# A change to a kernel

A Trainium2 kernel in raw Bass. Each change is traced through the code before it is run; then its result is given, and at the end why.

## The inputs

From the reference program:

~~~python
kernel_name = 'mk_decoder_postln_d1_seqx_r8_88cdb5'
~~~

The reference program's inputs, by name, type and shape:

~~~text
x: float32 [8, 256, 128]
ctx_1024: float32 [8, 512, 128]
L0_attn_ln_gamma: float32 [128]
L0_attn_ln_beta: float32 [128]
L0_attn_w_qkv: float32 [128, 3072]
L0_attn_w_out: float32 [1024, 128]
L0_attn_log_temp: float32 [1]
L0_xattn_Wq: float32 [128, 128]
L0_xattn_bq: float32 [128]
L0_xattn_Wk: float32 [128, 128]
L0_xattn_bk: float32 [128]
L0_xattn_Wv: float32 [128, 128]
L0_xattn_bv: float32 [128]
L0_xattn_ln_gamma: float32 [128]
L0_xattn_ln_beta: float32 [128]
L0_ffn_W1: float32 [512, 128]
L0_ffn_b1: float32 [512]
L0_ffn_W2: float32 [128, 512]
L0_ffn_b2: float32 [128]
~~~

## The kernel

This version passes the check below. Parts that the changes do not touch are left out, as marked.

~~~python
from contextlib import ExitStack
import numpy as np
import concourse.bass as bass
from concourse import mybir
F32, BF16 = mybir.dt.float32, mybir.dt.bfloat16
I16, U16, I32 = mybir.dt.int16, mybir.dt.uint16, mybir.dt.int32
ALU = mybir.AluOpType
ACT = mybir.ActivationFunctionType
AX = mybir.AxisListType
P = 128
B, N, D = 8, 256, 128
S = 512
HEADS, DH = 16, 64
# ... lines 14 to 18 left out
UNIT = 1024
BANK = 512
# ... lines 21 to 33 left out
def head_of(g, pos):
    return 4 * g + 2 * (pos % 2) + pos // 2
def decoder_layer(nc, x, ctx_in, at_g, at_b, w_qkv, w_out, log_temp, x_wq, x_bq, x_wk, x_bk, x_wv,
# ... lines 37 to 39 left out
    with ctx:
# ... lines 41 to 55 left out
        ps = ctx.enter_context(nc.psum_tensor("ps", [P, 8, BANK], F32))
        def sem(name):
            if name not in sems:
                sems[name] = ctx.enter_context(nc.semaphore(name))
            return sems[name]
# ... lines 61 to 69 left out
        gram = at(8, [B, D + 1], F32)
        cs_col = gram[:, :, D]
        xm = at(28, [B, D], F32)
        xbv_rows = at(32, [D], BF16)[0:3 * B]
        xw_n = at(62.5, [3, D], F32)
        w_qkv_i = at(64, [3 * INNER], I16)
        hT_i = at(84, [TOK], I16)
        diag6 = at(88, [6, P], F32)
# ... lines 78 to 80 left out
        abs_t = at(160, [3, UNIT], BF16)
        run_max = at(168, [3, UNIT], BF16)
# ... lines 83 to 129 left out
        ident = sb("ident", [P, P])
# ... lines 131 to 141 left out
        bv_sel = bv_fine[0:B].rearrange("p (b d) -> p b d", d=D)
        fine_ring = [at(184, [2, UNIT], I16), at(188, [2, UNIT], I16),
                     bv_fine[:].bitcast(I16).rearrange("p (u n) -> p u n", n=UNIT)]
        bk_sel = sb("bk_sel", [B, B, D])
        bkv = sb("bkv", [B, 2, D])
# ... lines 147 to 150 left out
        xw_T = sb("xw_T", [P, 2, D])
# ... lines 152 to 193 left out
        QKV_UNITS = 12
# ... lines 195 to 200 left out
        O_RING = 3
# ... lines 202 to 212 left out
        def _(sp):
# ... lines 214 to 219 left out
            sp.dma_start(ctx_sb[:, :, 0:D], ctx_in.rearrange("b (c p) d -> p (b c) d", p=P)).then_inc(sem("ctx_loaded"), 16)
            qk_g = qk.rearrange("p b g s n -> p (b g) s n")
            t_g = t_fine.rearrange("p b g j n -> p (b g) j n")
            def stage_group(phase, grp, slot):
                sp.wait_ge(sem(f"dots_{phase}_unit"), 2 * grp + 2)
                sp.dma_start(stage[:, slot], qk_g[:, grp]).then_inc(sem(f"staged_{phase}{slot}"), 16)
# ... lines 226 to 230 left out
            with sp.Fori(0, B * GROUPS // STAGES - 1) as it:
# ... lines 232 to 273 left out
        def _(pool):
            pl = nc.gpsimd
# ... lines 276 to 280 left out
            pl.memset(ones[:], 1.0)
            pl.memset(ones_b[:], 1.0)
            pl.memset(ones_bf[:], 1.0)
            pl.memset(minus[:], -OFFSET)
            pl.memset(ident[:], 0.0)
            link(pl.memset(mask[:], float(1.0 / np.sqrt(XDH))))
            link(pl.affine_select(out=ident[:], in_=ident[:], compare_op=ALU.not_equal, fill=1.0,
                                  base=0, pattern=[[-1, P]], channel_multiplier=1))
            m3 = mask[:].rearrange("p (h e) -> p h e", h=XHEADS)
            link(pl.affine_select(out=m3, in_=m3, compare_op=ALU.is_ge, fill=0.0, base=0,
                                  pattern=[[-XDH, XHEADS], [0, XDH]], channel_multiplier=1))
            link(pl.affine_select(out=m3, in_=m3, compare_op=ALU.is_ge, fill=0.0, base=XDH - 1,
                                  pattern=[[XDH, XHEADS], [0, XDH]], channel_multiplier=-1))
            pl.memset(col("eps"), EPS)
            pl.memset(col("floor"), FLOOR)
            pl.memset(fine_c[:], FINE)
            pl.memset(s512[:], float(S))
            pl.tensor_scalar(ident_b[:], ident[:], 1.0, 0.0, ALU.mult, ALU.add).then_inc(sem("consts"), 1)
            pl.memset(ctx_sb[:, :, D:D + 1], 1.0).then_inc(sem("ctx_ones"), 1)
            pool.wait_ge(sem("lt_loaded"), 16)
            link(pl.tensor_scalar(col("lt"), lt[:], 88.0, -80.0, ALU.min, ALU.max))
            link(pl.tensor_scalar(k_i[:], col("lt"), float(np.log2(np.e)), 0.0, ALU.mult, ALU.add))
            link(pl.tensor_scalar(col("k"), k_i[:], 1.0, 0.0, ALU.mult, ALU.add))
            hi = 0.693359375
            lo = float(np.log(2.0) - hi)
            link(pl.tensor_scalar(col("khi"), col("k"), -hi, 0.0, ALU.mult, ALU.add))
            link(pl.tensor_tensor(col("r0"), col("lt"), col("khi"), ALU.add))
            link(pl.tensor_scalar(col("klo"), col("k"), -lo, 0.0, ALU.mult, ALU.add))
            link(pl.tensor_tensor(col("r"), col("r0"), col("klo"), ALU.add))
            link(pl.tensor_scalar(col("p"), col("r"), 1.0 / 40320, 1.0 / 5040, ALU.mult, ALU.add))
            for f in (720.0, 120.0, 24.0, 6.0, 2.0, 1.0, 1.0):
                link(pl.tensor_tensor(col("p"), col("p"), col("r"), ALU.mult))
                link(pl.tensor_scalar(col("p"), col("p"), 1.0, 1.0 / f, ALU.mult, ALU.add))
# ... lines 314 to 323 stand in the diff
                link(pl.tensor_scalar(xbv_bf[:, k], rest[:], 1.0, 0.0, ALU.mult, ALU.add))
                ins = pl.tensor_scalar(xbv_parts[:, k], xbv_bf[:, k], 1.0, 0.0, ALU.mult, ALU.add)
                if k < 2:
                    link(ins)
                    link(pl.tensor_tensor(xbv_rest[:], rest[:], xbv_parts[:, k], ALU.subtract))
                    rest = xbv_rest
            ins.then_inc(sem("xbv_parts"), 1)
            pool.sem_inc(sem("fine"), 4)
            def fine_unit(unit):
                grp, u = unit // 2, unit % 2
                slot = grp % FINE_RING
                if u == 0 and grp >= FINE_RING:
                    pool.wait_ge(sem(f"transposed{slot}"), 16 * (grp // FINE_RING))
                pool.wait_ge(sem("row_scale"), unit + 1)
                for pos in range(4):
                    ins = pl.tensor_scalar(fine_ring[slot][:, u, pos * N:(pos + 1) * N],
                                           e_ring[:, unit % 4, pos], r_now[:, unit % 4, pos:pos + 1], FLOOR,
                                           ALU.mult, ALU.add)
                ins.then_inc(sem("fine"), 1)
            for unit in range(B * DOT_UNITS):
                fine_unit(unit)
            def x1_beta(q):
                pool.wait_ge(sem("x1_part"), 4)
                pool.wait_ge(sem("x1_part_act"), 4)
                pl.tensor_tensor(x1b[:, 4 * q:4 * q + 4], x1[:, 4 * q:4 * q + 4],
                                 gb_x[:, 1:2].to_broadcast((P, 4, D)), ALU.add).then_inc(sem("x1b_ready"), 1)
            def gamma_n2(q):
                pool.wait_ge(sem("n2_ready"), q + 1)
                pl.tensor_tensor(t1[:, 4 * q:4 * q + 4], t2[:, 4 * q:4 * q + 4],
                                 gb_x[:, 0:1].to_broadcast((P, 4, D)), ALU.mult).then_inc(sem("n2_scaled"), 1)
            def x2_b2(q):
                pool.wait_ge(sem("x2_ready"), q + 1)
                pool.wait_ge(sem("x2_ready_act"), q + 1)
                pl.tensor_tensor(x2b[:, 4 * q:4 * q + 4], x2[:, 4 * q:4 * q + 4],
# ... lines 358 to 363 left out
            pool.wait_ge(sem("hid_inv"), 1)
            pl.tensor_scalar(hid_i[:, 2], hid[:, 2], col("inv"), 0.0, ALU.mult, ALU.add)\
                .then_inc(sem("hid_i_pool"), 1)
        @block.tensor
        def _(pe):
            te = nc.tensor
            def mm(o_, l_, r_, start=True, stop=True):
                return te.matmul(o_, l_, r_, start=start, stop=stop)
            n_across = [0]
            def across_bf(bank):
                n_across[0] += 1
                pe.wait_ge(sem("diagonals"), n_across[0])
                mm(ps[:, bank, 0:P], ones_bf[:], diag_b[:, 0]).then_inc(sem("across"), 1)
            def across(bank, src, n):
                n_across[0] += 1
                pe.wait_ge(sem("diagonals"), n_across[0])
                for k in range(0, n, 4):
                    m = min(4, n - k)
                    last = mm(ps[:, bank + k // 4, 0:m * P],
                              ones[:], src[:, k:k + m].rearrange("p k n -> p (k n)"))
                last.then_inc(sem("across"), 1)
            pe.wait_ge(sem("consts"), 1)
            across(7, diag6, 2)
            for q in range(4):
                pe.wait_ge(sem("xn_ready"), q + 1)
                pe.wait_ge(sem("xn_act"), q + 1)
                for t in range(4 * q, 4 * q + 4):
                    last = te.transpose(ps[:, t // 4, (t % 4) * P:(t % 4 + 1) * P], xn[:, t], ident[:])
                if q % 2:
# ... lines 393 to 441 stand in the diff
            hT_t = hT_codes.rearrange("p (g k n) -> p g k n", g=GROUPS, k=4)
            def qkv_unit(gi, u, slot):
                for k in range(2):
                    if u < 8:
                        jj, kind, half = u // 4, (u // 2) % 2, u % 2
                        tok = half * UNIT + k * BANK
                        last = mm(ps[:, 2 * slot + k, :], w5[:, kind, gi, jj], hT_codes[:, tok:tok + BANK])
                    else:
                        last = mm(ps[:, 2 * slot + k, :], hT_t[:, gi, u - 8], w_v[:, k * BANK:(k + 1) * BANK])
                return last
            def free_slot(i, u, n, ring, dve, act_sem, dve_sem):
                acts, dves = split(n, dve)
                old = u - ring
                back = 1 if old < 0 else 0
                old %= n
                if old in dves:
                    pe.wait_ge(sem(dve_sem), (i + 1 - back) * len(dves) + rank(old, dves))
                else:
                    pe.wait_ge(sem(act_sem), (i + 1 - back) * len(acts) + rank(old, acts))
            pe.wait_ge(sem("w_codes"), 1)
            pe.wait_ge(sem("hT_codes"), 1)
            first = {1: ("hT_codes", 2), 2: ("w_codes", 2), 8: ("w_codes", 3)}
# ... lines 464 to 469 stand in the diff
                    ctx_work(gi * QKV_UNITS + u)
            pe.sem_inc(sem("dots_max_unit"), 2 * STAGES)
            def kv_main(half):
                mm(ps[:, 6 + half, :], xw_T[:, 0], a1[:, 4 * half:4 * half + 4].rearrange("p b d -> p (b d)"),
                   True, False)
            def kv_bias(half):
                for b in range(4 * half, 4 * half + 4):
                    last = mm(ps[:, 6 + half, (b % 4) * P:(b % 4 + 1) * P], bk_sel[:, b], r2,
                              False, b % 4 == 3)
                last.then_inc(sem("kv_ps"), 1)
            def xm_half(half):
                mm(ps[:, 6 + half, :], xw_n[:, 0], kvm[:, 4 * half:4 * half + 4].rearrange("p b d -> p (b d)"),
                   True, False)
                mm(ps[:, 6 + half, :], ident[:], ident[:].rearrange("p (o d) -> p o d", o=1).to_broadcast((P, 4, D)),
                   False, True).then_inc(sem("xm_ps"), 1)
            def xbv_part(part):
                for b in range(4 * part, 4 * part + 4):
                    last = mm(ps[:, 6, b:b + 1], kvm[:, b], xbq_col[:])
                last.then_inc(sem("xbv_ps"), 1)
            for gi in range(GROUPS):
                for u in range(QKV_UNITS):
                    n = gi * QKV_UNITS + u
                    if n < QKV_RING:
                        free_slot(GROUPS - 1, QKV_UNITS + n, QKV_UNITS, QKV_MAX_RING, QKV_MAX_DVE,
                                  "qkv_max_act", "qkv_max_dve")
                    else:
                        free_slot(gi, u, QKV_UNITS, QKV_RING, QKV_CODE_DVE, "qkv_code_act", "qkv_code_dve")
                    qkv_unit(gi, u, u % QKV_RING).then_inc(sem("qkv_code_unit"), 1)
# ... lines 498 to 523 left out
            def dots_unit(u, slot):
                cq, st = u % 2, stage[:, u // 2]
                for pos in (0, 2, 1, 3):
                    part = slice(DH * (pos // 2), DH * (pos // 2) + DH)
                    last = mm(ps[:, 2 * slot + pos // 2, (pos % 2) * N:(pos % 2 + 1) * N],
                              st[part, pos % 2, cq * P:(cq + 1) * P], st[part, 2 + pos % 2, :])
                return last
            with pe.Fori(0, B) as b:
# ... lines 532 to 539 left out
            te.transpose(ps[0:3 * B, 6, 0:D], xbv_parts[:].rearrange("p k b -> p (k b)"), ident[:])\
                .then_inc(sem("xbv_T_ps"), 1)
            pe.sem_inc(sem("dots_codes_unit"), 2 * STAGES)
            pe.sem_inc(sem("y_ready_u"), 3)
            across_bf(7)
            with pe.Fori(0, B) as b:
# ... lines 546 to 550 left out
            across(0, diag, 1)
# ... lines 552 to 554 left out
            for grp in range(B * GROUPS):
                b, g = grp // GROUPS, grp % GROUPS
                nth = grp // 2
                bank = 2 * (nth % O_RING) + g % 2
                if g % 2 == 0 and nth >= O_RING:
                    pe.wait_ge(sem("o_read"), nth - O_RING + 1)
                pe.wait_ge(sem("t_codes"), grp + 1)
                tc_ = t_codes[grp % 4].rearrange("p (c o m) n -> p c o m n", c=2, o=4)
                for pj in range(2):
                    pair = 2 * g + pj
                    cols = slice(pj * N, (pj + 1) * N)
                    for mc in range(2):
                        mm(ps[:, bank, cols], v_codes[:, 2 * b + mc, pair * P:(pair + 1) * P], minus[:],
                           mc == 0, False)
                    for mc in range(2):
                        for odd in range(2):
                            pos = 2 * odd + pj
                            hd = head_of(g, pos)
                            last = mm(ps[DH * odd:DH * odd + DH, bank, cols],
                                      v_codes[:, 2 * b + mc, hd * DH:(hd + 1) * DH],
                                      tc_[:, :, pos, mc, :], False, mc == 1)
                last.then_inc(sem("av_group"), 1)
                if grp == 6:
                    across(6, diag[:, 1:4], 3)
                if grp == 23:
                    pe.wait_ge(sem("mlp_codes"), 1)
                    b7 = ps[:, 7].bitcast(BF16).rearrange("p (k n) -> p k n", n=P)
                    for k in range(HC):
                        te.transpose(b7[:, k], w1_n[:, k], ident_b[:])
                    for k in range(HC):
                        last = te.transpose(b7[:, 4 + k], w2_n[:, k * P:(k + 1) * P], ident_b[:])
                    last.then_inc(sem("mlp_T_ps"), 1)
# ... lines 587 to 589 left out
            for b in range(B):
                pe.wait_ge(sem("o_codes_odd" if b % 2 else "o_codes"), b // 2 + 1)
                for cq in range(2):
                    t = 2 * b + cq
                    for j in range(8):
                        last = mm(ps[:, t // 4, (t % 4) * P:(t % 4 + 1) * P],
                                  o_codes[:, b, 2, j, cq * P:(cq + 1) * P], w_out_codes[:, j], j == 0, j == 7)
                if b % 2 == 1:
                    last.then_inc(sem("proj_bank"), 1)
            across(4, diag, 1)
            def transpose_x1(q):
                pe.wait_ge(sem("x1_part"), q + 1)
                pe.wait_ge(sem("x1_part_act"), q + 1)
                for t in range(4 * q, 4 * q + 4):
                    last = te.transpose(ps[:, 4 + t // 4, (t % 4) * P:(t % 4 + 1) * P], x1[:, t], ident[:])
                last.then_inc(sem("x1T_ps"), 1)
            def cross_attention(q):
                pe.wait_ge(sem("x1T_ready"), q + 1)
                rows = xbv_again[:, 2 * q:2 * q + 2].rearrange("k b (o d) -> k b o d", o=1)
                mm(ps[:, q].rearrange("p (b o d) -> p b o d", b=2, o=2), ones_b[:],
                   rows.to_broadcast((3, 2, 2, D)), True, False)
                for t in range(4 * q, 4 * q + 4):
                    last = mm(ps[:, t // 4, (t % 4) * P:(t % 4 + 1) * P], x1T[:, t * P:(t + 1) * P],
                              xm_again[:, t // 2], False, t % 4 == 3)
                last.then_inc(sem("att_ps"), 1)
# ... lines 615 to 621 left out
            across(4, diag, 2)
            b67 = ps[:, 6:8].rearrange("p a n -> p (a n)").bitcast(BF16).rearrange("p (k n) -> p k n", n=P)
            for h in range(2):
                pe.wait_ge(sem("x2_codes"), h + 1)
                for t in range(8 * h, 8 * h + 8):
                    last = te.transpose(b67[:, t], x2_c[:, t], ident_b[:])
                last.then_inc(sem("x2T_ps"), 1)
            for u in range(2 * HC):
# ... lines 630 to 633 left out
                    pe.wait_ge(sem("gelu_done"), u - 3)
                for k in range(2):
                    tok = h * UNIT + k * BANK
                    last = mm(ps[:, 2 * (u % 4) + k, :], w1T[:, hc * P:(hc + 1) * P], x2T[:, tok:tok + BANK])
                last.then_inc(sem("hid_ps"), 1)
            across(4, diag, 2)
            pe.wait_ge(sem("hid_codes"), HC)
            for t in range(TILES):
                for k in range(HC):
                    last = mm(ps[:, t // 4, (t % 4) * P:(t % 4 + 1) * P], hid_c[:, k, t * P:(t + 1) * P],
                              w2T[:, k], k == 0, k == HC - 1)
                if t % 4 == 3:
                    last.then_inc(sem("mlp_ps"), 1)
        @block.scalar
        def _(act):
            sc = nc.scalar
            act.dma_start(gbc[:, 0:1], at_g[:, None]).then_inc(sem("gb_loaded"), 16)
            act.dma_start(gbc[:, 1:2], at_b[:, None]).then_inc(sem("gb_loaded"), 16)
            act.dma_start(bkv[:, 0], x_bk[None, :].to_broadcast((B, D))).then_inc(sem("bkv_loaded"), 16)
            act.dma_start(bkv[:, 1], x_bv[None, :].to_broadcast((B, D))).then_inc(sem("bkv_loaded"), 16)
            for k, src in enumerate((x_wq, x_wk, x_wv)):
                act.dma_start(xw_n[:, k], src).then_inc(sem("xw_loaded"), 16)
            act.dma_start(lt[:], log_temp[None, :].to_broadcast((P, 1))).then_inc(sem("lt_loaded"), 16)
            act.dma_start(xbq_col[:], x_bq[:, None]).then_inc(sem("xbq_loaded"), 16)
            act.dma_start(b1_col[:], b1.rearrange("(c p) -> p c", p=P)).then_inc(sem("b1_loaded"), 16)
            def sqrt_of(name):
                act.wait_ge(sem(name + "_var"), 1)
                sc.activation(sd[:], mv[:, :, 1], ACT.Sqrt, bias=col("eps"), scale=1.0)\
                    .then_inc(sem(name + "_sd"), 1)
# ... lines 663 to 672 stand in the diff
                for t in range(4 * q + 2, 4 * q + 4):
                    ins = sc.activation(xn[:, t], x_in[:, t], ACT.Identity, scale=rsd[:, t:t + 1], bias=nmr0[:, t:t + 1])
                ins.then_inc(sem("xn_act"), 1)
            act.wait_ge(sem("gb_codes"), 1)
            for half in range(2):
                act.wait_ge(sem("xnT_ps"), half + 1)
                sc.activation(hT[:, half * UNIT:(half + 1) * UNIT],
# ... lines 680 to 701 stand in the diff
            def qkv_max_units():
                acts, _ = split(QKV_UNITS, QKV_MAX_DVE)
                act.sem_inc(sem("qkv_max_act"), len(acts))
                for gi in range(GROUPS):
                    for k, u in enumerate(acts):
                        n, nth = gi * QKV_UNITS + u, gi * len(acts) + k
# ... lines 708 to 727 stand in the diff
            act.wait_ge(sem("qkv_scale"), 1)
            for gi in range(GROUPS):
                for k, u in enumerate(acts):
                    nth = gi * len(acts) + k
                    act.wait_ge(sem("qkv_code_unit"), gi * QKV_UNITS + u + 1)
                    act.wait_ge(sem("cast_a"), nth + 1)
                    s = 2 * (u % QKV_RING)
                    sc.activation(code_i[:, k % 4], ps[:, s:s + 2].rearrange("p a n -> p (a n)"), ACT.Identity,
                                  scale=col("g_qkv"), bias=col("floor")).then_inc(sem("qkv_code_act"), 1)
                    if nth == 18:
                        act.wait_ge(sem("xm_ps"), 2)
                        sc.activation(xm.rearrange("p b d -> p (b d)"), ps[:, 6:8].rearrange("p a n -> p (a n)"),
                                      ACT.Copy).then_inc(sem("xm_ready"), 1)
                    if nth == 25:
                        act.wait_ge(sem("xbv_ps"), 2)
                        sc.activation(xbv_col[:], ps[:, 6, 0:B], ACT.Copy).then_inc(sem("xbv_ready"), 1)
            act.wait_ge(sem("dots_grow"), 1)
            max_units("dots", DOT_UNITS, B, DOT_MAX_DVE, DOT_RING, col("temp_grow"))
            act.wait_ge(sem("xbv_T_ps"), 1)
            sc.activation(xbv_rows, ps[0:3 * B, 6, 0:D], ACT.Copy).then_inc(sem("xbv_rows"), 1)
            sc.activation(col("warm"), col("eps"), ACT.Exp)
            act.wait_ge(sem("dots_scale"), 1)
            act.sem_inc(sem("exp_done"), 4)
            scale_reg = act.alloc_register("s_dots_bits")
            act.reg_load(scale_reg, col("s_dots")[0:1].bitcast(I32))
            with act.Fori(0, B) as b:
                for u in range(DOT_UNITS):
                    unit = b * DOT_UNITS + u
                    if u % 2 == 0:
                        act.wait_ge(sem("neg_max"), b * 4 + u // 2 + 1)
                    act.wait_ge(sem("fine"), unit + 1)
                    for pos in range(4):
                        ins = sc.activation(e_ring[:, u % 4, pos], y_ring[:, u % 4, pos], ACT.Exp,
                                            scale=scale_reg, bias=neg_max[:, u % 4, pos:pos + 1],
                                            accum_out=row_sums[:, bass.ds(unit * 4 + pos, 1)])
                    ins.then_inc(sem("exp_done"), 1)
            act.wait_ge(sem("fine"), B * DOT_UNITS + 4)
            for nth in range(2 * B):
                bank = 2 * (nth % O_RING)
                src = ps[:, bank:bank + 2].rearrange("p a n -> p (a n)")
                act.wait_ge(sem("av_group"), 2 * nth + 2)
                if nth >= 4:
                    act.wait_ge(sem("o_folded"), max(nth - 4, 1))
                if nth < 2 * B - 1:
                    sc.activation(abs_o[nth % 4], src, ACT.Abs, scale=GROW).then_inc(sem("o_abs"), 1)
                else:
                    act.wait_ge(sem("o_last"), 2)
                sc.activation(o_pair(nth // 4, nth % 4), src, ACT.Copy).then_inc(sem("o_read"), 1)
                if nth == 12:
                    act.wait_ge(sem("mlp_T_ps"), 1)
                    b7 = ps[:, 7].bitcast(BF16)
                    sc.activation(w1T[:], b7[:, 0:HID], ACT.Copy)
                    sc.activation(w2T[:].rearrange("p k n -> p (k n)"), b7[:, HID:2 * HID], ACT.Copy)\
# ... lines 781 to 783 left out
            for bb in range(B // 2):
                sc.activation(o_iv[:, bb, 1], o_fv[:, bb, 1], ACT.Identity, scale=col("g_o"),
                              bias=col("floor")).then_inc(sem("o_i_act"), 1)
            sc.activation(col("warm"), col("eps"), ACT.Sqrt)
            act.wait_ge(sem("proj_scale"), 1)
            for q in range(4):
                sc.activation(p_i[:, 4 * q:4 * q + 4].rearrange("p t d -> p (t d)"), ps[:, q, :],
                              ACT.Identity, scale=col("g_proj"), bias=col("floor")).then_inc(sem("p_i"), 1)
            def sqrt_part(name, q):
                act.wait_ge(ln_sem(name, "var"), ln_count(name, q))
                sc.activation(sd[:, 4 * q:4 * q + 4], mv[:, 4 * q:4 * q + 4, 1], ACT.Sqrt, bias=col("eps"),
                              scale=1.0).then_inc(ln_sem(name, "sd"), 1)
            def x1T_part(q):
                act.wait_ge(sem("x1T_ps"), q + 1)
                sc.activation(x1T[:, q * BANK:(q + 1) * BANK], ps[:, 4 + q, :], ACT.Copy).then_inc(sem("x1T_ready"), 1)
            def norm2(q):
                act.wait_ge(ln_sem("ln2", "shift"), ln_count("ln2", q))
                for t in range(4 * q, 4 * q + 4):
                    ins = sc.activation(t2[:, t], ps[:, t // 4, (t % 4) * P:(t % 4 + 1) * P], ACT.Identity,
                                        scale=rsd[:, t:t + 1], bias=nmr[:, t:t + 1])
                ins.then_inc(sem("n2_ready"), 1)
            def norm_act(name, dst, src, q, done):
                act.wait_ge(ln_sem(name, "shift"), ln_count(name, q))
                for t in range(4 * q + 2, 4 * q + 4):
                    ins = sc.activation(dst[:, t], src[:, t], ACT.Identity, scale=rsd[:, t:t + 1], bias=nmr[:, t:t + 1])
# ... lines 809 to 827 left out
            sc.activation(col("warm"), col("eps"), ACT.Gelu)
            act.wait_ge(sem("x2T_ps"), 2)
            sc.activation(x2T[:, UNIT:], ps[:, 7].bitcast(BF16), ACT.Copy).then_inc(sem("x2T_act"), 1)
            act.wait_ge(sem("b1_loaded"), 16)
            for u in range(2 * HC):
# ... lines 833 to 835 left out
                sc.activation(hid[:, hc, h * UNIT:(h + 1) * UNIT], ps[:, s:s + 2].rearrange("p a n -> p (a n)"),
                              ACT.Gelu, scale=col("s_x2w1"), bias=b1_col[:, hc:hc + 1]).then_inc(sem("gelu_done"), 1)
            sc.activation(col("warm"), col("eps"), ACT.Sqrt)
            act.wait_ge(sem("hid_inv"), 1)
            for hc in (1, 3):
                sc.activation(hid_i[:, hc], hid[:, hc], ACT.Copy, scale=col("inv")).then_inc(sem("hid_i_act"), 1)
# ... lines 842 to 846 left out
        def _(dve):
# ... lines 848 to 859 left out
            def across(vals, n, dg, bank, res, grown=0):
                across_send(vals, n, dg, grown)
                across_take(n, bank, res)
            n_taken = [0]
            def across_send(vals, n, dg, grown=0):
                for k in range(n):
                    ins = ts(dg[:, k], ident[:], vals[:, k:k + 1], GROW if k < grown else 1.0, ALU.mult, ALU.mult)
                ins.then_inc(sem("diagonals"), 1)
            def across_bf(bank):
                ts(diag_b[:, 0], ident_b[:], col("m"), None, ALU.mult).then_inc(sem("diagonals"), 1)
                across_take(1, bank, col("x"))
            def across_take(n, bank, res):
                n_taken[0] += 1
                dve.wait_ge(sem("across"), n_taken[0])
                for k in range(0, n, 4):
                    m = min(4, n - k)
                    ins = ve.tensor_reduce(res[:, k:k + m],
                                           ps[:, bank + k // 4, 0:m * P].rearrange("p (k n) -> p k n", n=P),
# ... lines 878 to 894 left out
            across_send(m6, 2, diag6, 2)
# ... lines 896 to 907 left out
            ts(col("beta"), gb_i[:, 1:2], s4[:, 1:2], None, ALU.mult).then_inc(sem("gb_codes"), 1)
# ... lines 909 to 933 left out
            link(ts(m6[:, 3:4], d_max[:, 0:1], d_max[:, 1:2], None, ALU.max))
            across(m6[:, 2:4], 2, diag6[:, 2:4], 7, x6[:, 2:4], 2)
            scale_of(x6[:, 2:4], 2, s4[:, 2:4], i4[:, 2:4], done="wh_scale")
            def h_codes(half):
                cols = slice(half * UNIT, (half + 1) * UNIT)
                ts(hT_i[:, cols], hT[:, cols], i4[:, 3:4], FLOOR, ALU.mult, ALU.add).then_inc(sem("hT_i"), 1)
                dve.wait_ge(sem("hT_i"), half + 1)
                ve.tensor_copy(hT_codes[:, cols], hT_i[:, cols]).then_inc(sem("hT_codes"), 1)
            def w_piece(k):
                dve.wait_ge(sem("w_qkv_i"), k + 1)
                ve.tensor_copy(w_codes[:, k * INNER:(k + 1) * INNER], w_qkv_i[:, k * INNER:(k + 1) * INNER])\
                    .then_inc(sem("w_codes"), 1)
            h_codes(0)
            w_piece(0)
            h_codes(1)
            w_piece(1)
            link(ts(col("s_hw"), s4[:, 3:4], s4[:, 2:3], None, ALU.mult))
            ts(col("k_hw"), col("s_hw"), HALF_RANGE, None, ALU.mult)
            w_piece(2)
            def temperature():
                dve.wait_ge(sem("temp_raw"), 1)
                link(ts(col("t4096"), col("temp_raw"), 4096.0, None, ALU.mult))
                link(ve.tensor_copy(ci[:, 0:1], col("t4096")))
                link(ve.tensor_copy(col("tn"), ci[:, 0:1]))
                link(ve.tensor_tensor(col("over"), col("tn"), col("t4096"), ALU.is_gt))
                link(ve.tensor_tensor(col("tn"), col("tn"), col("over"), ALU.subtract))
                link(ts(col("temp"), col("tn"), 1.0 / 4096, None, ALU.mult))
                ts(col("temp_grow"), col("temp"), GROW, None, ALU.mult).then_inc(sem("dots_grow"), 1)
            EARLY = 1
# ... lines 963 to 969 stand in the diff
                for u in dves:
                    order.remove(u)
                    order.insert(u - EARLY, u)
                for i in range(iters):
                    for u in order:
                        s = 2 * (u % ring)
                        if u in dves:
                            nth = i * len(dves) + dves.index(u)
                            dve.wait_ge(sem(f"{phase}_max_unit"), i * n + u + 1 + prime)
                            absmax(d_max[:, nth:nth + 1],
                                   ps[:, s:s + 2].rearrange("p a n -> p (a n)")).then_inc(sem(f"{phase}_max_dve"), 1)
# ... lines 981 to 987 stand in the diff
                                .then_inc(sem(f"{phase}_folded"), 1)
                k = (total - 1) % 3
                others = [j for j in range(3) if j != k]
                dve.wait_ge(sem(f"{phase}_folded"), total + 2)
                for j in others:
                    link(ve.tensor_tensor(run_max[:, k], run_max[:, k], run_max[:, j], ALU.max))
                dve.wait_ge(sem(f"{phase}_max_dve"), (iters + 1) * len(dves))
                link(ve.tensor_reduce(col("md"), d_max[:, 0:iters * len(dves)], AX.X, ALU.max))
                link(ts(cb[:, 0:1], col("md"), grow, None, ALU.mult))
                dve.wait_ge(sem(f"{phase}_max_act"), len(acts) + total)
# ... lines 998 to 1011 stand in the diff
                ve.tensor_tensor(kvm[:, 4 * half:4 * half + 4],
                                 ps[:, 6 + half].rearrange("p (b d) -> p b d", d=D),
                                 mask[:].rearrange("p (o d) -> p o d", o=1).to_broadcast((P, 4, D)),
                                 ALU.mult).then_inc(sem("kv_ready"), 1)
# ... lines 1016 to 1021 stand in the diff
                if u in dves:
                    k = dves.index(u)
                    dve.wait_ge(sem("qkv_code_dve"), (gi + 1) * len(dves) + k + 1)
                    src = code_i[:, 4 + k]
                else:
                    k = acts.index(u)
                    dve.wait_ge(sem("qkv_code_act"), (gi + 1) * len(acts) + k + 1)
                    src = code_i[:, k % 4]
                if u < 8:
                    jj, kind, half = u // 4, (u // 2) % 2, u % 2
                    ins = ve.tensor_copy(qk_h[:, half, :, gi, 2 * kind + jj], src.rearrange("p (b n) -> p b n", n=N))
                else:
                    ins = ve.tensor_copy(v_g[:, gi, u - 8], src)
                if u in acts:
                    ins.then_inc(sem("cast_a"), 1)
                else:
                    ins.then_inc(sem("cast_v"), 1)
            for gi in range(GROUPS):
                for u in range(QKV_UNITS):
                    if gi * QKV_UNITS + u in (11, 15):
                        kv_mask((gi * QKV_UNITS + u) // 15)
                    if u in dves:
                        dve.wait_ge(sem("qkv_code_unit"), gi * QKV_UNITS + u + 1)
                        s = 2 * (u % QKV_RING)
                        ts(code_i[:, 4 + dves.index(u)], ps[:, s:s + 2].rearrange("p a n -> p (a n)"),
                           col("g_qkv"), FLOOR, ALU.mult, ALU.add).then_inc(sem("qkv_code_dve"), 1)
# ... lines 1048 to 1054 stand in the diff
            scale_of(col("x"), 1, col("s_dots"), col("i_dots"), factor=col("k_qq"))
            link(ts(col("g_dots"), col("s_qq"), col("temp"), col("i_dots"), ALU.mult, ALU.mult))
            ts(col("ns_dots"), col("s_dots"), -1.0, None, ALU.mult).then_inc(sem("dots_scale"), 1)
            dve.wait_ge(sem("dots_scale"), 1)
            link(ts(col("shift"), col("g_dots"), 1.0e-30, None, ALU.max))
            link(ve.reciprocal(col("shift"), col("shift")))
            for k in range(2):
                ins = ts(shift[:, k * P:(k + 1) * P], ones[:], col("shift"), FLOOR, ALU.mult, ALU.mult)
            link(ins)
            dve.wait_ge(sem("xbv_rows"), 1)
            dve.sem_inc(sem("y_ready_u"), 1)
            def codes(unit, half, k, heads):
                slot = 2 * half + k
                for pos in heads:
                    ins = ve.tensor_tensor_reduce(
                        y_ring[:, slot, pos], ps[:, 2 * slot + pos // 2, (pos % 2) * N:(pos % 2 + 1) * N], shift,
                        col("g_dots"), -3.0e38, ALU.add, ALU.max, row_max[:, half, 4 * k + pos:4 * k + pos + 1])
                if heads[-1] == 3:
                    ins.then_inc(sem("y_ready_u"), 1)
            def row_reciprocal(grp, half):
                dve.wait_ge(sem("exp_done"), 2 * grp + 6)
                ve.reciprocal(row_inv[:, half], row_sums[:, 8 * grp:8 * grp + 8]).then_inc(sem("row_inv"), 1)
            def row_scale(grp, half):
                dve.wait_ge(sem("row_inv"), grp + 1)
                ts(r_now[:, 2 * half:2 * half + 2].rearrange("p u h -> p (u h)"), row_inv[:, half], FINE, None,
                   ALU.mult).then_inc(sem("row_scale"), 2)
            def step(grp, half, new, old):
                dve.wait_ge(sem("y_ready_u"), 2 * grp + 6)
                if new:
# ... lines 1084 to 1115 left out
            across(col("m"), 1, diag, 0, col("x"), 1)
# ... lines 1117 to 1121 left out
            def late_weights(grp):
# ... lines 1123 to 1134 left out
                if grp == 13:
                    for last in range(B * GROUPS - FINE_RING, B * GROUPS):
                        dve.wait_ge(sem(f"transposed{last % FINE_RING}"), 16 + 16 * (last // FINE_RING))
# ... lines 1138 to 1151 left out
            def fold_o(nth):
                dve.wait_ge(sem("o_abs"), nth + 1)
                if nth == 0:
                    return
                if nth > 1:
                    dve.wait_ge(sem("o_folded"), nth - 1)
                ve.tensor_tensor(run_o[:, 0], abs_o[0] if nth == 1 else run_o[:, 0], abs_o[nth % 4], ALU.max)\
# ... lines 1159 to 1207 left out
            across(col("m"), 1, diag, 4, col("x"), 1)
# ... lines 1209 to 1296 left out
            def affine(name, src_max, bank, s_out):
                across(src_max, 2, diag, bank, x2c[:])
# ... lines 1299 to 1316 left out
            for u in range(2 * HC):
                dve.wait_ge(sem("gelu_done"), u + 1)
                part = hid[:, u // 2, (u % 2) * UNIT:(u % 2 + 1) * UNIT]
                ve.tensor_reduce(m8[:, 0, u:u + 1], part, AX.X, ALU.max)
                ins = ve.tensor_reduce(m8[:, 1, u:u + 1], part, AX.X, ALU.min, negate=True)
# ... lines 1322 to 1371 left out
~~~

## The check

Each version is built for the chip and then run in the instruction-level simulator with its race detector on. The run must end, and the outputs must be finite and agree with the reference within bounds. A version can fail by a data race, a semaphore race, a deadlock, NaN or inf, wrong values, a read of memory that it has not written, or a refusal by the build. The simulator fills memory that was never written with NaN and refuses most reads of bytes that still belong to an earlier tile.

## Change 1, to the kernel above

~~~diff
--- before.py
+++ after.py
@@ -314,10 +314,6 @@
             link(pl.tensor_scalar(k_i[:], col("k"), 128.0, 127.0 * 128, ALU.mult, ALU.add))
             link(pl.tensor_scalar(col("2k"), k_i[:].bitcast(BF16), 1.0, 0.0, ALU.mult, ALU.add))
             pl.tensor_tensor(col("temp_raw"), col("p"), col("2k"), ALU.mult).then_inc(sem("temp_raw"), 1)
-            pool.wait_ge(sem("gb_codes"), 1)
-            pl.memset(run_max, 0.0).then_inc(sem("run_max_zero"), 1)
-            pool.wait_ge(sem("qkv_scale"), 1)
-            pl.memset(run_max, 0.0).then_inc(sem("run_max_zero"), 1)
             pool.wait_ge(sem("xbv_ready"), 1)
             rest = xbv_col
             for k in range(3):
@@ -393,49 +389,46 @@
                     last.then_inc(sem("xnT_ps"), 1)
             pe.wait_ge(sem("xw_loaded"), 48)
             for k in range(2):
-                last = te.transpose(ps[:, 6, k * P:(k + 1) * P], xw_n[:, 1 + k], ident[:])
+                last = te.transpose(ps[:, 7, (2 + k) * P:(3 + k) * P], xw_n[:, 1 + k], ident[:])
             last.then_inc(sem("xw_T_ps"), 1)
-            across(7, diag6[:, 2:4], 2)
-            def gram_half(b, part):
-                bank, pos = (6, 7, 6)[b // 3], b % 3
-                for k in range(2 * part, 2 * part + 2):
+            def gram_of(b):
+                bank, pos = 4 + b // 3, b % 3
+                for k in range(4):
                     last = mm(ps[:, bank, pos * (D + 1):(pos + 1) * (D + 1)], ctx_sb[:, 4 * b + k, 0:D],
                               ctx_sb[:, 4 * b + k], k == 0, k == 3)
-                if part == 1 and b in (2, 5, 7):
+                if b in (2, 5, 7):
                     last.then_inc(sem("gram_ps"), 1)
+            pe.wait_ge(sem("ctx_ones"), 1)
+            pe.wait_ge(sem("ctx_loaded"), 16)
+            for b in range(4):
+                gram_of(b)
+            across(7, diag6[:, 2:4], 2)
+            for b in range(4, B):
+                gram_of(b)
             def sums_of_ctx():
                 te.transpose(ps[0:B, 7, 0:D], cs_col, ident[:])
                 mm(ps[0:B, 7, D:2 * D], cs_col, xw_T[:, 1], True, False)
                 mm(ps[0:B, 7, D:2 * D], s512[:], bkv[0:1, 1], False, True).then_inc(sem("cs_r2_ps"), 1)
-            def a1_main(half):
-                for b in range(4 * half, 4 * half + 4):
-                    mm(ps[:, 6 + half, (b % 4) * P:(b % 4 + 1) * P], gram[:, b, 0:D], xw_T[:, 1], b % 4 == 0, False)
+            def a1_main(half, b):
+                mm(ps[:, 6 + half, b * P:(b + 1) * P], gram[:, 4 * half + b, 0:D], xw_T[:, 1], b == 0, False)
             def a1_bias(half):
                 mm(ps[:, 6 + half, :], cs_T, bv_sel[:, 4 * half:4 * half + 4].rearrange("p b d -> p (b d)"),
                    False, True).then_inc(sem("a1_ps"), 1)
             def ctx_work(n):
-                if n == 6:
-                    pe.wait_ge(sem("ctx_loaded"), 16)
-                    pe.wait_ge(sem("ctx_ones"), 1)
+                if n == 12:
                     pe.wait_ge(sem("xw_T"), 1)
-                if n == 12:
                     pe.wait_ge(sem("wh_scale"), 1)
-                if n == 18:
-                    pe.wait_ge(sem("gram_ready"), 1)
-                if 6 <= n < 22:
-                    gram_half((n - 6) // 2, n % 2)
-                if n == 27:
                     pe.wait_ge(sem("gram_ready"), 3)
-                    pe.wait_ge(sem("bias_rows"), 1)
+                    pe.wait_ge(sem("bias_rows"), 3)
                     sums_of_ctx()
-                if n == 28:
-                    a1_main(0)
-                if n == 31:
+                if n in (15, 16, 17, 18):
+                    a1_main(0, n - 15)
+                if n == 21:
                     pe.wait_ge(sem("cs_r2"), 1)
                     a1_bias(0)
-                if n == 32:
-                    a1_main(1)
-                if n == 34:
+                if n in (24, 25, 26, 27):
+                    a1_main(1, n - 24)
+                if n == 30:
                     a1_bias(1)
             w5 = w_codes.rearrange("p (s g j c) -> p s g j c", s=3, g=GROUPS, j=2)
             w_v = w_codes[:, 2 * INNER:3 * INNER]
@@ -464,6 +457,8 @@
             for gi in range(GROUPS):
                 for u in range(QKV_UNITS):
                     free_slot(gi, u, QKV_UNITS, QKV_MAX_RING, QKV_MAX_DVE, "qkv_max_act", "qkv_max_dve")
+                    if gi == 0 and u == 2:
+                        pe.wait_ge(sem("gram_ready"), 2)
                     if gi == 0 and u in first:
                         pe.wait_ge(sem(first[u][0]), first[u][1])
                     qkv_unit(gi, u, u % QKV_MAX_RING).then_inc(sem("qkv_max_unit"), 1)
@@ -663,10 +658,12 @@
             act.wait_ge(sem("consts"), 1)
             sc.activation(col("warm"), col("eps"), ACT.Sqrt)
             act.wait_ge(sem("bkv_loaded"), 32)
-            for b in range(B):
-                sc.activation(bv_sel[:, b], bkv[:, 1], ACT.Copy, scale=ident[0:B, b:b + 1])
-                ins = sc.activation(bk_sel[:, b], bkv[:, 0], ACT.Copy, scale=ident[0:B, b:b + 1])
-            ins.then_inc(sem("bias_rows"), 1)
+            def bias_rows(first, end):
+                for b in range(first, end):
+                    sc.activation(bv_sel[:, b], bkv[:, 1], ACT.Copy, scale=ident[0:B, b:b + 1])
+                    ins = sc.activation(bk_sel[:, b], bkv[:, 0], ACT.Copy, scale=ident[0:B, b:b + 1])
+                ins.then_inc(sem("bias_rows"), 1)
+            bias_rows(0, 4)
             sqrt_of("ln0")
             act.wait_ge(sem("ln0_shift"), 1)
             for q in range(4):
@@ -680,22 +677,30 @@
                               ps[:, 2 * half:2 * half + 2].rearrange("p a n -> p (a n)"), ACT.Identity,
                               bias=col("beta"), scale=col("gamma")).then_inc(sem("hT_ready"), 1)
             act.wait_ge(sem("xw_T_ps"), 1)
-            sc.activation(xw_T[:].rearrange("p k n -> p (k n)"), ps[:, 6, 0:2 * P], ACT.Copy).then_inc(sem("xw_T"), 1)
+            sc.activation(xw_T[:].rearrange("p k n -> p (k n)"), ps[:, 7, 2 * P:4 * P], ACT.Copy).then_inc(sem("xw_T"), 1)
+            def gram_eviction(part):
+                b0, nb = 3 * part, (3, 3, 2)[part]
+                act.wait_ge(sem("gram_ps"), part + 1)
+                sc.activation(gram[:, b0:b0 + nb].rearrange("p b d -> p (b d)"), ps[:, 4 + part, 0:nb * (D + 1)],
+                              ACT.Copy).then_inc(sem("gram_ready"), 1)
+            bias_rows(4, 6)
+            gram_eviction(0)
             act.wait_ge(sem("wh_scale"), 1)
             for k in range(3):
+                if k == 2:
+                    gram_eviction(1)
                 sc.activation(w_qkv_i[:, k * INNER:(k + 1) * INNER], w_qkv_f[:, k * INNER:(k + 1) * INNER], ACT.Copy,
                               scale=i4[:, 2:3]).then_inc(sem("w_qkv_i"), 1)
             def ctx_evictions(n):
-                for part, at_n, bank, b0, nb in ((0, 13, 6, 0, 3), (1, 20, 7, 3, 3), (2, 24, 6, 6, 2)):
-                    if n == at_n:
-                        act.wait_ge(sem("gram_ps"), part + 1)
-                        sc.activation(gram[:, b0:b0 + nb].rearrange("p b d -> p (b d)"), ps[:, bank, 0:nb * (D + 1)],
-                                      ACT.Copy).then_inc(sem("gram_ready"), 1)
-                if n == 28:
+                if n == 1:
+                    gram_eviction(2)
+                if n == 6:
+                    bias_rows(6, 8)
+                if n == 14:
                     act.wait_ge(sem("cs_r2_ps"), 1)
                     sc.activation(cs_r2[:].rearrange("p k d -> p (k d)"), ps[0:B, 7, 0:2 * D], ACT.Copy)\
                         .then_inc(sem("cs_r2"), 1)
-                if n == 37:
+                if n == 32:
                     act.wait_ge(sem("a1_ps"), 2)
                     sc.activation(a1.rearrange("p b d -> p (b d)"), ps[:, 6:8].rearrange("p a n -> p (a n)"),
                                   ACT.Copy).then_inc(sem("a1_ready"), 1)
@@ -708,20 +713,25 @@
                         act.wait_ge(sem("qkv_max_unit"), n + 1)
                         act.wait_ge(sem("qkv_folded"), nth + 1)
                         s = 2 * (u % QKV_MAX_RING)
-                        sc.activation(abs_t[:, nth % 3], ps[:, s:s + 2].rearrange("p a n -> p (a n)"),
+                        sc.activation(run_max[:, nth] if nth < 3 else abs_t[:, nth % 3],
+                                      ps[:, s:s + 2].rearrange("p a n -> p (a n)"),
                                       ACT.Abs, scale=GROW).then_inc(sem("qkv_max_act"), 1)
                         ctx_evictions(n)
             def max_units(phase, n, iters, dve, ring, scale):
                 acts, _ = split(n, dve)
                 act.sem_inc(sem(f"{phase}_max_act"), len(acts))
                 prime = 2 * STAGES if phase == "dots" else 0
-                with act.Fori(0, iters) as i:
+                def batch(i, first):
                     for k, u in enumerate(acts):
                         act.wait_ge(sem(f"{phase}_max_unit"), i * n + u + 1 + prime)
                         act.wait_ge(sem(f"{phase}_folded"), i * len(acts) + k + 1)
                         s = 2 * (u % ring)
-                        sc.activation(abs_t[:, k % 3], ps[:, s:s + 2].rearrange("p a n -> p (a n)"),
+                        sc.activation(run_max[:, k] if first and k < 3 else abs_t[:, k % 3],
+                                      ps[:, s:s + 2].rearrange("p a n -> p (a n)"),
                                       ACT.Abs, scale=scale).then_inc(sem(f"{phase}_max_act"), 1)
+                batch(0, True)
+                with act.Fori(0, iters - 1) as i:
+                    batch(i + 1, False)
             qkv_max_units()
             acts, _ = split(QKV_UNITS, QKV_CODE_DVE)
             act.sem_inc(sem("qkv_code_act"), len(acts))
@@ -963,7 +973,7 @@
             def max_pass(phase, n, iters, dve_units, ring, grow):
                 acts, dves = split(n, dve_units)
                 dve.sem_inc(sem(f"{phase}_max_dve"), len(dves))
-                dve.sem_inc(sem(f"{phase}_folded"), 3)
+                dve.sem_inc(sem(f"{phase}_folded"), 6)
                 prime = 2 * STAGES if phase == "dots" else 0
                 total = iters * len(acts)
                 order = list(range(n))
@@ -981,7 +991,7 @@
                             continue
                         nth = i * len(acts) + acts.index(u)
                         k = nth % 3
-                        if nth < total - 1:
+                        if 3 <= nth < total - 1:
                             dve.wait_ge(sem(f"{phase}_max_act"), len(acts) + nth + 1)
                             dve.wait_ge(sem(f"{phase}_folded"), nth + 1)
                             ve.tensor_tensor(run_max[:, k], run_max[:, k], abs_t[:, k], ALU.max)\
@@ -998,14 +1008,12 @@
                 link(ve.tensor_tensor(run_max[:, k], run_max[:, k], abs_t[:, k], ALU.max))
                 link(ve.tensor_reduce(col("m"), run_max[:, k], AX.X, ALU.max))
                 link(ts(col("m"), cb[:, 0:1], col("m"), None, ALU.max))
-            dve.wait_ge(sem("run_max_zero"), 1)
             max_pass("qkv", QKV_UNITS, GROUPS, QKV_MAX_DVE, QKV_MAX_RING, GROW)
             across_bf(7)
             scale_of(col("x"), 1, col("s_qkv"), col("i_qkv"), factor=col("k_hw"))
             ts(col("g_qkv"), col("s_hw"), col("i_qkv"), None, ALU.mult).then_inc(sem("qkv_scale"), 1)
             link(ts(col("s_qq"), col("s_qkv"), col("s_qkv"), None, ALU.mult))
             ts(col("k_qq"), col("s_qq"), HALF_RANGE, None, ALU.mult)
-            temperature()
             dve.wait_ge(sem("qkv_scale"), 1)
             def kv_mask(half):
                 dve.wait_ge(sem("kv_ps"), half + 1)
@@ -1016,6 +1024,7 @@
             acts, dves = split(QKV_UNITS, QKV_CODE_DVE)
             dve.sem_inc(sem("qkv_code_dve"), len(dves))
             dve.sem_inc(sem("cast_a"), 4)
+            temperature()
             qk_h = qk.rearrange("p (f b) g s n -> p f b g s n", f=2)
             v_g = v_codes.rearrange("p (g k) n -> p g k n", k=4)
             def cast_unit(gi, u):
@@ -1048,7 +1057,6 @@
                     if u:
                         cast_unit(gi, u - 1)
                 cast_unit(gi, QKV_UNITS - 1)
-            dve.wait_ge(sem("run_max_zero"), 2)
             dve.wait_ge(sem("dots_grow"), 1)
             max_pass("dots", DOT_UNITS, B, DOT_MAX_DVE, DOT_RING, col("temp_grow"))
             across_bf(7)
~~~

### Trace

1. The hunks, in order.
- Pool: both `memset(run_max, 0.0)` calls go, with the waits on `gb_codes` and `qkv_scale` and the `run_max_zero` increments.
- PE: the `xw_n` transposes move to `ps[:, 7, 256:512]`. The Gram matmuls move ahead of the qkv loop, into banks `4 + b // 3`. `ctx_work` moves to n = 12, 15-18, 21, 24-27, 30, and waits `bias_rows` 3.
- PE: a new wait `gram_ready` 2 at gi = 0, u = 2.
- ACT: `bias_rows` is split into (0,4), (4,6), (6,8).
- ACT: `xw_T` is read from bank 7; `gram_eviction` reads banks 4, 5, 6; evictions at n = 1, 6, 14, 32.
- ACT: the first three Abs results go to `run_max`; the first dots batch is peeled out of `Fori`.
- DVE: `folded` is primed with 6; folds start at nth = 3.
- DVE: the `run_max_zero` waits go; `temperature()` moves a few lines later.

2. Bank 7. PE issues the two transposes into columns 256:512 (`xw_T_ps`), Gram b = 0..3 (banks 4, 4, 4, 5), then `across(7, diag6[:, 2:4], 2)`. With n = 2, m = 2, that matmul writes `ps[:, 7, 0:256]`, and DVE's `across_take` reads the same columns. ACT reads `ps[:, 7, 2 * P:4 * P]` after `act.wait_ge(sem("xw_T_ps"), 1)`. The columns are disjoint; the bank is shared, on all 128 partitions. Are the accesses ordered?

3. What orders the PE write. The `across` matmul waits only on `diagonals` >= 2. DVE raises it in `across(m6[:, 2:4], 2, diag6[:, 2:4], 7, x6[:, 2:4], 2)`, after `link(ts(m6[:, 3:4], d_max[:, 0:1], d_max[:, 1:2], ...))`. The lines 909 to 933 before it are left out. The printed producer for this stage is `hT_ready`, raised by ACT's `hT` activations, and the `xw_T` copy is issued after them. A wait on `hT_ready` 2 shows that the `hT` activations completed and says nothing of the copy that follows. The copy raises only `xw_T`, and the sole printed wait on `xw_T` is PE's at n = 12, long after `across`. In the old code the copy read bank 6, which PE left alone until `pe.wait_ge(sem("xw_T"), 1)` at n = 6. The Trainium skill, "PSUM — Partial Sum Buffer", states that two different engines on one bank and quadrant collide even on disjoint columns, reads against reads included, and that the guard must be by bank and quadrant. So ACT's read of bank 7 is unordered, in the printed lines, against both PE's `across` write and DVE's `tensor_reduce`. The copy would normally finish first, since DVE has a reduction to do, but timing is not order.

4. The transposes against the first `across(7, diag6, 2)`. DVE's read of bank 7 columns 0:256 must end before PE writes 256:512. PE waits `xn_ready` 1..4 before the transposes; the position of DVE's first `across_take` lies in lines 896 to 907, left out. No printed line settles it.

5. Gram groups. Each output is 129 fp32 columns, three per bank, 387 <= 512. Groups in a bank run one after another with `start` at k = 0, so a later start clears written-bits only of finished groups. Inputs are covered by `ctx_ones` 1 and `ctx_loaded` 16. `gram_ps` reaches 1, 2, 3 at b = 2, 5, 7. Eviction 0 reads bank 4 while PE writes bank 5; eviction 1 reads bank 5 while PE writes 6. These are distinct banks.

6. Ring against Gram banks. `QKV_MAX_RING` is left out; banks 6 and 7 were in use beside it in the old loop, which limits the ring to banks 0..5. Slot 2 is banks 4 and 5, first written at u = 2, behind `gram_ready` 2, which covers both evictions. Slots 0 and 1 follow `hT_codes`, downstream of the `hT` reads. Bank 6 is rewritten at n = 15, after `gram_ready` 3 at n = 12. That line closes it.

7. Deadlock test. ACT: `gram_eviction(0)` needs b = 2, issued before `across`. `wh_scale` needs `across`, which PE reaches after b = 3. `gram_eviction(1)` needs b = 5, issued with no further wait. PE's `w_codes` waits need `w_qkv_i` pieces 0, 1, 2, all reachable. The evictions at n = 1, 6, 14, 32 fire only if u = 1, 6, 2, 8 are ACT units; `QKV_MAX_DVE` is left out, and the old positions show only u = 0, 1, 4, 8. PE at n = 12 needs ACT past n = 6, at n = 21 past n = 14; both lie behind. No cycle appears in the printed lines.

8. The a1 group. Bank 6 starts at n = 15 (b = 0), b = 1..3 overwrite on clear bits, and n = 21 accumulates. Bank 7 starts at n = 24, after `cs_r2` 1 at n = 21 shows ACT's read done. `sums_of_ctx` at n = 12 follows `xw_T` and `wh_scale`. `bv_sel` is complete at `bias_rows` 3. `a1_ps` reaches 2 at n = 30, read at n = 32. Ordered throughout.

9. The `folded` count. It starts at 6, and folds nth = 3..total-2 add total-4. ACT's nth waits for nth + 1: nth = 0..5 pass at once, writing `run_max[0..2]` and `abs_t[0..2]`. nth = 6 needs 7, fold 3, which frees `abs_t[:, 0]`. Fold 3 waits `max_act` >= len(acts) + 4, covering nth = 0..3. Fold 6 waits 7, the previous write of `run_max[:, 0]`. The end value is total + 2, equal to `dve.wait_ge(..., total + 2)`. The count agrees, and `run_max` is written before any read.

10. Removed waits. The first write of `run_max` (offset 168, overlapping `abs_t[:, 2]`'s range only if units make it so; `at` is left out) formerly followed `gb_codes`; ACT itself waits `gb_codes` earlier. The dots-phase write must follow DVE's last qkv read; ACT waits `qkv_scale` 1, raised after that reduction. In the peeled batch `i * n` is a plain integer, and the loop runs i + 1 = 1..7. Both orders hold.

11. `temperature()` still precedes `dve.wait_ge(sem("dots_grow"), 1)`, and Pool reaches `temp_raw` without the removed waits. Its `link` chain is intact.

12. Weighing. Counts, accumulation groups and initial writes hold, and no new operand is illegal. The fault found is in step 3: ACT's `xw_T` copy shares bank 7 with PE's second `across` write and DVE's read, with no printed wait between them. The columns are disjoint, so values would survive in the simulator, and a pass remains possible if the detector tracks bytes or time only, or if lines 909 to 933 hold a wait on `xw_T`. The unseen unit split leaves a smaller chance of a hang. On the printed lines the forecast is a PSUM bank conflict on bank 7, met before the qkv loop.

Verdict before the run: it fails with a data race (chance of passing: 42 in 100).

### Result

The version failed with a data race.

~~~text
PsumBankConflict: PSUM bank conflict (core 0): PE WRITE(ps) and the earlier Activation READ(ps) both use PSUM bank 7, partitions 0-31, and nothing orders them: the earlier instruction is Activation instruction #31 and engine PE is only synchronized with Activation instructions through #30.
Prior Instruction I-2136 : ACT Activation wait:S[xw_T_ps]>=1 out=[dt.float32@xw_T_set:[[256, 128], [1, 256]]] in=[dt.float32@ps_set+3840:[[4096, 128], [1, 256]], 0, 1, 0] func=ActivationFunctionType.Copy  update:S[xw_T]++1
Current Instruction I-828 :  PE Matmult wait:S[diagonals]>=2 out=[dt.float32@ps_set+3584:[[4096, 128], [1, 256]]] in=[dt.float32@mem_set+22784:[[51200, 128], [1, 256]], dt.float32@ones_set:[[128, 128], [1, 128]]] start_tensor_calc=True stop_tensor_calc=True tile_size=(128, 128) tile_position=(0, 0)  update:S[across]++1
~~~

## Trying a fix

Step 3 found this fault: I-2136 is ACT's `xw_T` copy (Activation #31, where PE has seen only #30), and I-828 is PE's second `across` write in bank 7. PE needs a wait on `xw_T` before that write; it also orders DVE's read through `across`.

~~~diff
--- before.py
+++ after.py
@@ -403,4 +403,5 @@
             for b in range(4):
                 gram_of(b)
+            pe.wait_ge(sem("xw_T"), 1)
             across(7, diag6[:, 2:4], 2)
             for b in range(4, B):
~~~

The wait puts PE's write after the copy's completion. It adds no printed cycle: the copy needs `xw_T_ps` and the `hT` activations, all fed by work issued before this `across`. What the first fault may hide weighs more: the earlier write of `gram` may meet a left-out tile at the same offset, and the evictions at n = 1, 6, 14 and 32 need those units on ACT. A pass is somewhat likelier than not. Chance of passing: 72 in 100.

The patched version passed the check.

The run confirms that the wait on `xw_T` removes the bank 7 conflict and that nothing behind it fails in the simulator; the patched version was not run on a chip. The patch cures the fault and keeps the change. It leaves the `xw_T` wait at n = 12 redundant. The forecast lists n = 6 as an eviction; the code there calls `bias_rows(6, 8)`. Its two risks rested on left-out lines.

## Why change 1 failed

The rule that decides comes from the Trainium skill, "PSUM — Partial Sum Buffer": two engines on one bank and quadrant need ordering, even on disjoint columns. Before the change the copy read bank 6, which PE left alone until its `xw_T` wait at `n == 6`.

On a chip the run would go wrong whenever the accesses overlap in time, with a `PSUM_COLLISION` error and mostly wrong reads; such an overlap is not run.

The trace in hindsight. Step 3 decided the forecast and holds: it rested on left-out DVE lines, and the message settles that they do not order the copy before the matmul. "Would normally finish first" was a guess, not run. Steps 1 and 7 list n = 6 among the evictions, where the code calls `bias_rows(6, 8)`; the forecast does not turn on it.

Steps 4, 6, 7 and 10 also rested on left-out lines. The patched version keeps those places and settles them for the simulator only: the unit split does not hang, and the transposes raise no conflict. The offset 22784 = 88·256 + 256 shows that `at` counts KiB, so `abs_t` (160 to 166) does not overlap `run_max` (168).

To carry over. When a change moves a PSUM staging area into free columns of a bank that another matmul writes, check that this matmul and the read that evacuates the area are ordered, by a direct wait or through a chain of other waits. Disjoint columns give no protection within a bank and quadrant, and a wait placed for the old bank may now come too late.
